# A change to a kernel

A Trainium2 kernel in raw Bass. Each change is traced through the code before it is run; then its result is given, and at the end why.

## The inputs

From the reference program:

~~~python
kernel_name = 'mk_gnn_resnorm_d2_gnn_r64_11d99d'
~~~

The reference program's inputs, by name, type and shape:

~~~text
x: float32 [50000, 256]
src: int32 [25000]
dst: int32 [25000]
edge_weight: float32 [25000]
node_vec: float32 [50000]
L0_gnn_W_mean: float32 [256, 256]
L0_gnn_b_mean: float32 [256]
L0_gnn_W_ego: float32 [256, 128]
L0_gnn_b_ego: float32 [128]
L0_gnn_W_nb: float32 [256, 128]
L0_gnn_b_nb: float32 [128]
L0_gnn_gate_weight: float32 []
L0_gnn_gate_bias: float32 []
L1_gnn_W1: float32 [4, 256, 256]
L1_gnn_b1: float32 [4, 256]
L1_gnn_W2: float32 [4, 256, 64]
L1_gnn_b2: float32 [4, 64]
L1_gnn_A1: float32 [4, 129, 129]
L1_gnn_ab1: float32 [4, 129]
L1_gnn_A2: float32 [4, 129, 1]
L1_gnn_ab2: float32 [4, 1]
~~~

## The kernel

This version passes the check below. Parts that the changes do not touch are left out, as marked.

~~~python
import numpy as np
import concourse.bass as bass
from concourse import mybir
from contextlib import ExitStack
F32, F32R, F16 = mybir.dt.float32, mybir.dt.float32r, mybir.dt.float16
BF16, I32 = mybir.dt.bfloat16, mybir.dt.int32
ALU, ACT = mybir.AluOpType, mybir.ActivationFunctionType
AX = mybir.AxisListType
P, D = 128, 256
HEADS, HID, FEAT = 4, 256, 64
ATT = 2 * FEAT + 1
EPS = 1e-5
HALF = 5
# ... lines 14 to 20 left out
    def wait(self, back=0):
# ... lines 22 to 25 left out
        per = self.base + self.n - first
# ... lines 27 to 59 left out
def build(nc, x, src, dst, edge_weight, node_vec, W_mean, b_mean, W_ego, b_ego, W_nb, b_nb, gate_weight,
          gate_bias, W1, b1, W2, b2, A1, ab1, A2, ab2, out):
    N, E = x.shape[0], src.shape[0]
    NT = N // P
    ITER = NT // (2 * HALF)
    assert ITER * 2 * HALF == NT
# ... lines 66 to 68 left out
    assert N < 1 << 16
    NCH = ET // CHUNK
    with ExitStack() as ctx:
# ... lines 72 to 84 left out
        hc_tab = nc.dram_tensor("hc_tab", [N + P, 2, U], F32).ap()
# ... lines 86 to 125 left out
        nv = sb("nv", [P, NT + 1])
        gates = sb("gates", [P, NT + 1, 3])
# ... lines 128 to 163 left out
        with nc.Block() as block:
            @block.sync
            def _(sp):
                n = [0]
                def load(dst_, src_):
                    sp.dma_start(dst_, src_).then_inc(in_sem, 16)
                    n[0] += 1
                for to, vec in ((tmp_i[:, 0, :], src), (tmp_i[:, 1, :], dst), (ew[:, :], edge_weight)):
                    sp.dma_start(to[:, 0:EC], vec[0:P * EC].rearrange("(p t) -> p t", p=P)).then_inc(key_sem, 16)
                load(nv[:, 0:NT], node_vec[0:P * NT].rearrange("(p t) -> p t", p=P))
                sp.wait_ge(const_ready, 1)
                for to, vec in ((tmp_i[:, 0, :], src), (tmp_i[:, 1, :], dst), (ew[:, :], edge_weight)):
                    sp.dma_start(to[0:ER, EC:ET], vec[P * EC:E].unsqueeze(1)).then_inc(key_sem, 16)
                load(nv[:, NT:NT + 1], node_vec[N - P:N].unsqueeze(1))
# ... lines 178 to 188 left out
            def _(pool):
# ... lines 190 to 192 left out
                hop.done(g.memset(tmp_i[:, 0, EC:ET], N))
# ... lines 194 to 213 left out
            def _(act):
# ... lines 215 to 244 left out
                rest = N - P * NT
                act.dma_start(hc_tab[P * NT:N, 0, :], zero_row[0:rest, :]).then_inc(c_zeroed, 16)
                act.dma_start(hc_tab[N:N + P, :, :], zero_row[:, :].unsqueeze(1).to_broadcast([P, 2, U]))\
# ... lines 248 to 332 left out
        TEN = 2 * HALF
        XB = 3
        X = [tmp(f"X{s}", [P, HALF, D]) for s in range(XB)]
        H = [tmp(f"H{s}", [P, HALF, U]) for s in range(2)]
        O = [tmp(f"O{s}", [P, HALF, D]) for s in range(2)]
# ... lines 338 to 347 left out
        o_out = [sem(f"o_out{s}") for s in range(2)]
# ... lines 349 to 351 left out
        mv_done, var_ready, sd_ready, r_done, nb_ready, o_done = (sem(n) for n in (
            "mv_done", "var_ready", "sd_ready", "r_done", "nb_ready", "o_done"))
        x_main = x[0:P * NT].rearrange("(p t) d -> p t d", p=P)
        c_main = hc_tab[0:P * NT].rearrange("(p t) two d -> p t two d", p=P)
        h_main = hc_tab[0:P * NT].rearrange("(p t) two d -> p t two d", p=P)
        o_main = out[0:P * NT].rearrange("(p t) d -> p t d", p=P)
        PAIRS = ET // 2
        rec2 = tmp("rec2", [P, ET, 4])
        oh = tmp("oh", [P, TEN, 2 * DIG], F16)
        hist = tmp("hist", [P, 2 * DIG])
        scan = tmp("scan", [P, 2 * DIG])
        first_at = tmp("first_at", [P, 2 * DIG])
        SR = 5
        sel = tmp("sel", [P, SR, CHUNK])
        sel_row = tmp("sel_row", [P, SR, CHUNK])
        sel_i = tmp("sel_i", [P, SR, 2, CHUNK], I32)
        idx1 = tmp("idx1", [P, SR, CHUNK], I32)
        junk = tmp("junk", [P, 2, 2, DIG])
        first_low = tmp("first_low", [P, 2 * DIG])
        BANKS = ((4, 6), (5, 7))
        FORTH = (earlier16, rest16, ones16, ident16, earlier_up, rest_down)
        BACK = (earlier_back, rest_back, ones_back, ident_back, up_back, down_back)
        STREAMS = (FORTH, BACK)
        FOLD = P * PAIRS
        first_ready, look_b = sem("first_ready"), sem("look_b")
        pair_ready, look_a, sel_a, sel_b, conv_done, conv_shifted, idx_ready, folded = (sem(n) for n in (
            "pair_ready look_a sel_a sel_b conv_done conv_shifted idx_ready folded").split())
        rec_out = [sem(f"rec_out{b}") for b in range(SR)]
        rec_in = sem("rec_in")
        CHUNKS_IN = [len(range(b, NCH, SR)) for b in range(SR)]
        RS = 16
        SLOTS = [len(range(q, ET, RS)) for q in range(RS)]
        BIG = float(1 << 20)
        ends = tmp("ends", [P, ET])
        in_head = tmp("in_head", [P, ET])
        count = tmp("count", [P, ET])
        all_one = tmp("all_one", [P, ET])
        row_a = tmp("row_a", [P, ET])
        row_b = tmp("row_b", [P, ET])
        own_row = tmp("own_row", [P, 1])
        goes_on = tmp("goes_on", [P, 1])
        xg = [tmp(f"xg{q}", [P, D]) for q in range(RS)]
        AC = 8
        acc = [tmp(f"acc{q}", [P, D]) for q in range(AC)]
        cn = [tmp(f"cn{q}", [P, U]) for q in range(RS)]
        AR = 4
        accT = [tmp(f"accT{b}", [P, 2, D]) for b in range(AR)]
        carry = tmp("carry", [P, D])
        head_c = tmp("head_c", [P, U])
        carry_c = tmp("carry_c", [P, U])
        deg_all = tmp("deg_all", [P, 2])
        tab_ready, dve3 = sem("tab_ready"), sem("dve3")
        xg_in = [sem(f"xg_in{q}") for q in range(RS // 2)]
        cn_out = [sem(f"cn_out{q}") for q in range(RS // 2)]
        acc_ready, turned, turned_out, prod_ready, cn_ready = (sem(n) for n in (
            "acc_ready", "turned", "turned_out", "prod_ready", "cn_ready"))
        first_turned, mask_ready, carry_ready, carry_out, head_in, fix_ready, fix_out = (sem(n) for n in (
            "first_turned", "mask_ready", "carry_ready", "carry_out", "head_in", "fix_ready", "fix_out"))
        LASTR = (ET - 1) % AC
        PUT_LAG = 13
        SORT1, SORT2, TABLES, SUMS, FIX = 1, 111, 221, 223, 382
        PER = {SUMS: 7}
        NODE, PRODS = (1, 2, 3), (5, 6, 7)
        LEAD_X, LAG_P, LATE = 4, 2, 2
        def tiles_of(now, begin, late=0):
            w = now - begin - late
            return range(PER[begin] * w // TEN, PER[begin] * (w + 1) // TEN) if w >= 0 else ()
        def pairs(j, i, begin):
            s = j * TEN + i - begin
            return s, s % TEN, s // TEN
        def rounds(eng, round_):
            for j in range(ITER):
                round_(j)
        with nc.Block() as block:
            @block.sync
            def _(sp):
                def load(h):
                    if h >= XB:
                        sp.wait_ge(a_done, (h - XB + 1) * HALF)
                    if h < 2 * ITER:
                        sp.dma_start(X[h % XB][:, :, :], x_main[:, h * HALF:(h + 1) * HALF, :])\
                            .then_inc(x_in[h % XB], 16)
                    else:
                        sp.dma_start(X[h % XB][:, 0, :], x[N - P:N]).then_inc(x_in[h % XB], 16)
                def store(j, s):
# ... lines 437 to 446 stand in the diff
                                 zero_row[:, :].unsqueeze(1).to_broadcast([P, hi - lo, U])).then_inc(c_zeroed, 16)
                def half(j, s, clears):
                    if 2 * j + s + XB <= 2 * ITER:
                        load(2 * j + s + XB)
                    store(j, s)
                    if clears and s == 0:
                        clear(j)
                for h in range(XB):
                    load(h)
                for s in range(2):
# ... lines 457 to 476 stand in the diff
            def _(pool):
                g = nc.gpsimd
                last = pool.to_reg(N - 1)
                last_half = pool.to_reg(2 * (N + P) - 1)
                def sort_pass(k, source, table):
                    def place(c, b):
                        pool.wait_ge(idx_ready, c + (1 + k * NCH))
                        pool.sem_inc(pool_hop, 1)
                        for q in range(CHUNK):
                            t = q // 2 * PAIRS + c * 2 + q % 2
                            g.indirect_dma_start(out=table,
                                                 out_offset=bass.IndirectOffsetOnAxis(idx1[:, b, q:q + 1], 0),
                                                 in_=source[:, t, :], in_offset=None).then_inc(rec_out[b], 16)
                    for c in range(NCH):
                        place(c, c % SR)
                    for b in range(SR):
                        pool.wait_ge(rec_out[b], (k + 1) * CHUNKS_IN[b] * 64)
                sort_pass(0, rec, rec_mid)
                g.dma_start(rec2[:, :, :], rec_mid.rearrange("(p t) f -> p t f", p=P)).then_inc(rec_in, 16)
                pool.wait_ge(rec_in, 16)
                sort_pass(1, rec2, rec_tab)
                flat = rec_tab.rearrange("(p t) f -> p t f", p=P)
                g.dma_start(rec[:, :, :], flat).then_inc(rec_in, 16)
                with nc.allow_non_contiguous_dma(reason="one key for each partition"):
                    g.dma_start(edge_key[0:P - 1, 0:1], flat[1:P, 0, 0:1]).then_inc(rec_in, 16)
                    g.dma_start(edge_key[1:P, 1:2], flat[0:P - 1, ET - 1, 0:1]).then_inc(rec_in, 16)
                pool.wait_ge(c_zeroed, 16 * (CLEARS + 2))
                pool.wait_ge(tab_ready, 1)
                def fetch(t, q):
                    if q % 2 == 0:
                        if after(t, RS):
                            pool.wait_ge(acc_ready, t - (RS - 2))
                        pool.sem_inc(pool_hop, 1)
                    g.indirect_dma_start(out=xg[q % RS][:, :], out_offset=None, in_=x,
                                         in_offset=bass.IndirectOffsetOnAxis(idx_s[:, t, 0:1], 0))\
                        .then_inc(xg_in[q // 2], 16)
                def put(t, q):
                    if q % 2 == 0:
                        pool.wait_ge(cn_ready, t + 2)
                        pool.sem_inc(pool_hop, 1)
                    g.indirect_dma_start(out=hc_halves, out_offset=bass.IndirectOffsetOnAxis(idx_s[:, t, 2:3], 0),
                                         in_=cn[q][:, :], in_offset=None, bounds_check=last_half, oob_is_err=False)\
                        .then_inc(cn_out[q // 2], 16)
                for t in range(ET + PUT_LAG):
                    if t >= PUT_LAG:
                        put(t - PUT_LAG, (t - PUT_LAG) % RS)
                    if t < ET:
                        fetch(t, t % RS)
                for r in range(RS // 2):
                    pool.wait_ge(cn_out[r], (SLOTS[2 * r] + SLOTS[2 * r + 1]) * 16)
                g.dma_start(head_c[:, :], hc_tab[N:N + P, 0, :]).then_inc(head_in, 16)
                pool.wait_ge(fix_ready, 1)
                g.indirect_dma_start(out=hc_halves, out_offset=bass.IndirectOffsetOnAxis(fix_i[:, 0:1], 0),
                                     in_=carry_c[:, :], in_offset=None, bounds_check=last_half, oob_is_err=False)\
                    .then_inc(fix_out, 16)
                pool.wait_ge(fix_out, 16)
            @block.scalar
            def _(act):
                a = nc.scalar
                def copy_x(p):
                    act.wait_ge(xt_ready, p + 1)
                    if p >= XR:
                        act.wait_ge(p_ready, 2 * (p - XR) + 2)
                    many = min(2, NT + 1 - 2 * p)
                    a.activation(xT[p % XR][:, 0:many, :], bank[0][:, 0:many * D].rearrange("p (t d) -> p t d", t=many),
                                 ACT.Copy).then_inc(xt_copied, 1)
                def seed(t):
                    if t >= 3:
                        act.wait_ge(h_done, t - 2)
                    elif t == 0:
                        act.wait_ge(opened, 1)
                    a.activation(bank[NODE[t % 3]][:, :], bias_all[:, :], ACT.Copy).then_inc(seeded, 1)
                def select(k, s, w, r):
                    act.wait_ge(look_b, s + (1 + k * PAIRS))
                    if w % 2 == 0 and (k or after(s, TEN)):
                        act.wait_ge(conv_done, (r * SR + w // 2 - SR + 1 + k * NCH) * 2)
                    act.sem_inc(act_hop, 1)
                    q = w % 2 * 2 + 1
                    a.activation(junk[:, 1, w % 2, :], bank[BANKS[w % 2][1]][:, 0:DIG], ACT.Relu,
                                 accum_out=sel[:, w // 2, q:q + 1]).then_inc(sel_b, 1)
                def root(t0, s, n):
                    act.wait_ge(var_ready, t0 + 1)
                    a.activation(sd_s[:, s * HALF:s * HALF + n], var_s[:, s * HALF:s * HALF + n], ACT.Sqrt)\
                        .then_inc(sd_ready, 1)
                def norm(t, half, i):
                    s, k = i // HALF, i % HALF
                    act.wait_ge(nb_ready, half + 1)
                    if after(t, TEN) and k == 0:
# ... lines 565 to 570 stand in the diff
                        act.wait_ge(prod_ready, 2 * (p - AR) + 2)
                    a.activation(accT[p % AR][:, :, :], bank[4][:, :].rearrange("p (t d) -> p t d", t=2), ACT.Copy)\
                        .then_inc(turned_out, 1)
                def main_part(t):
                    act.wait_ge(prod_ready, t + 1)
                    if t >= RS:
                        act.wait_ge(cn_out[t % RS // 2], t // RS * 32)
                    a.activation(cn[t % RS][:, :], bank[PRODS[t % 3]][:, 0:U], ACT.Copy, scale=row_b[:, t:t + 1])\
                        .then_inc(cn_ready, 1)
                def sums(p):
                    if p < PAIRS:
                        copy_sum(p)
                    if LAG_P <= p < PAIRS + LAG_P:
                        main_part(2 * (p - LAG_P))
                        main_part(2 * (p - LAG_P) + 1)
                def side(j, i):
                    now = j * TEN + i
                    for k, begin in enumerate((SORT1, SORT2)):
                        if begin <= now < begin + PAIRS:
                            select(k, *pairs(j, i, begin))
                    for p in tiles_of(now, SUMS, LATE):
                        sums(p)
                    if now == FIX + 1:
                        act.wait_ge(carry_ready, 1)
                        a.activation(carry[:, :], bank[4][:, 0:D], ACT.Copy).then_inc(carry_out, 1)
                    if now == FIX + 3:
                        act.wait_ge(turned, PAIRS + 1)
                        a.activation(accT[0][:, 0, :], bank[5][:, 0:D], ACT.Copy).then_inc(turned_out, 1)
                def round_(j):
                    for i in range(TEN):
                        t = j * TEN + i
                        if t + 2 <= NT:
                            seed(t + 2)
                        if t % 2 == 0 and t + LEAD_X <= NT:
                            copy_x((t + LEAD_X) // 2)
                        if later(j):
                            if i == 2:
                                root(j * 2 - 1, 1, HALF)
                            if i < HALF - 1:
                                norm(t - (TEN - 1), j * 2 - 2, i + 1)
                            elif i < TEN - 1:
                                norm(t - (TEN - 1), j * 2 - 1, i + 1)
                        if i == 7:
                            root(j * 2, 0, HALF)
                        if i == TEN - 1:
                            norm(j * TEN, j * 2, 0)
                        side(j, i)
                for p in range(LEAD_X // 2):
                    copy_x(p)
                seed(0)
                seed(1)
                rounds(act, round_)
                root(ITER * 2 - 1, 1, HALF)
                for k in range(1, TEN):
                    norm(NT - TEN + k, ITER * 2 - 2 + k // HALF, k)
                root(ITER * 2, 0, 1)
                norm(NT, ITER * 2, 0)
            @block.vector
            def _(dve):
                v = nc.vector
                st = Steps(dve, dve3)
                def first(t, i):
                    s, k = i // HALF, i % HALF
                    dve.wait_ge(p_ready, t + 1)
                    if after(t, TEN):
                        dve.wait_ge(o_done, t - (TEN - 1))
                        if k == 0:
                            dve.wait_ge(h_out[s], (t - i) // TEN * 16 if isinstance(t, int) else hround[0] * 16)
                    if k == 0:
                        many = HALF if not isinstance(t, int) or t < NT else 1
                        v.tensor_copy(H[s][:, 0:many, D:D + 3], gates[:, bass.ds(t, many), :])
                    v.scalar_tensor_tensor(out=H[s][:, k, 0:D], in0=bank[NODE[t % 3]][:, 0:D],
                                           scalar=gates[:, bass.ds(t, 1), 1], in1=X[t // HALF % XB][:, k, :], op0=ALU.mult,
                                           op1=ALU.add).then_inc(a_done, 1)
                def add(t, i):
                    s, k = i // HALF, i % HALF
                    dve.wait_ge(a_done, t + 1)
                    v.scalar_tensor_tensor(out=H[s][:, k, 0:D], in0=bank[NODE[t % 3]][:, D:2 * D],
                                           scalar=gates[:, bass.ds(t, 1), 2], in1=H[s][:, k, 0:D], op0=ALU.mult,
                                           op1=ALU.add).then_inc(h_done, 1)
                def stat(t, i):
                    s, k = i // HALF, i % HALF
                    dve.wait_ge(h_done, t + 1)
                    v.bn_stats(stats[:, i, :], H[s][:, k, 0:D]).then_inc(s_done, 1)
                def variances(t_end, half, s, n):
                    dve.wait_ge(s_done, t_end)
                    dve.sem_inc(dve_hop, 1)
                    for k in range(n):
                        ins = v.bn_aggr(mv[:, s * HALF + k, :], stats[:, s * HALF + k, :])
                    ins.then_inc(mv_done, 1)
                    dve.wait_ge(mv_done, half + 1)
                    v.tensor_scalar(var_s[:, s * HALF:s * HALF + n], mv[:, s * HALF:s * HALF + n, 1], 1.0 + EPS,
                                    EPS * EPS, ALU.mult, ALU.add).then_inc(var_ready, 1)
                def scales(half, s, n):
                    sl = slice(s * HALF, s * HALF + n)
# ... lines 666 to 694 left out
                def pair_digits(k, s, w):
                    if k or after(s, TEN):
                        dve.wait_ge(look_b, s - 5 + k * PAIRS)
                    for h in range(2):
                        ins = v.tensor_scalar(oh[:, w, h * DIG:(h + 1) * DIG], iota_d[:, :],
                                              dig[:, k, bass.ds(s + (w % 2 * (PAIRS - 1) + h), 1)], None, ALU.is_equal)
                    ins.then_inc(pair_ready, 1)
                def select(k, s, w):
# ... lines 703 to 705 left out
                    v.scalar_tensor_tensor(out=junk[:, 0, w % 2, :], in0=iota_d[:, :],
                                           scalar=dig[:, k, bass.ds(s + w % 2 * (PAIRS - 1), 1)],
# ... lines 708 to 755 left out
                def tables():
# ... lines 757 to 761 left out
                    st.done(v.tensor_scalar(own_row[:, :], iota_p[:, :], 2.0, float(2 * N), ALU.mult, ALU.add))
# ... lines 763 to 766 left out
                    st.done(v.tensor_scalar(pad_neg[:, :], key, float(N), None, ALU.is_ge))
                    st.done(v.tensor_copy(idx_s[:, :, 0], rec[:, :, 1]))
                    st.done(v.tensor_scalar(idx_s[:, :, 1], key, float(N - 1), None, ALU.min))
# ... lines 770 to 835 left out
                def run_sum(t, q, n):
# ... lines 837 to 841 left out
                    v.scalar_tensor_tensor(out=acc[t % AC][:, :], in0=acc[(t - 1) % AC][:, :],
                                           scalar=same[:, bass.ds(t, 1)], in1=xg[q][:, :], op0=ALU.mult,
# ... lines 844 to 864 left out
                def round_(j):
                    hround[0] = j
                    for i in range(TEN):
                        first(j * TEN + i, i)
                        if i == 0 and later(j):
                            stat(j * TEN - 1, TEN - 1)
                            variances(j * TEN, j * 2 - 1, 1, HALF)
                        elif i:
                            stat(j * TEN + (i - 1), i - 1)
                        add(j * TEN + i, i)
                        if i == 2 and later(j):
                            scales(j * 2 - 1, 1, HALF)
                        if i == 5:
                            variances(j * TEN + HALF, j * 2, 0, HALF)
                        if i == 7:
                            scales(j * 2, 0, HALF)
                        side(j, i)
                rounds(dve, round_)
                stat(NT - 1, TEN - 1)
                variances(NT, ITER * 2 - 1, 1, HALF)
                scales(ITER * 2 - 1, 1, HALF)
                hround[0] = ITER
                first(NT, 0)
                add(NT, 0)
                stat(NT, 0)
                variances(NT + 1, ITER * 2, 0, 1)
                scales(ITER * 2, 0, 1)
            @block.tensor
            def _(pe):
                t_ = nc.tensor
                def turn(p):
                    if p:
                        pe.wait_ge(xt_copied, p)
                    for t in range(2 * p, min(2 * p + 2, NT + 1)):
                        h, k = t // HALF, t % HALF
# ... lines 900 to 940 left out
                def sort_step(k, s, w, r):
                    if isinstance(s, int) and s == 0:
                        start_places(k)
                    elif after(s, 2):
# ... lines 945 to 999 left out
                def round_(j):
                    for i in range(TEN):
                        t = j * TEN + i
                        product(t)
                        if t % 2 == 0 and t + LEAD_X <= NT:
# ... lines 1005 to 1012 left out
                product(NT)
# ... lines 1014 to 1043 left out
        with nc.Block() as block:
            @block.gpsimd
            def _(pool):
                g = nc.gpsimd
                def fetch(u, s):
# ... lines 1049 to 1052 left out
                    g.tensor_copy(u_idx[:, s, :, :], idx_s[:, bass.ds(u * 2, 2), :]).then_inc(u_full, 1)
                    pool.wait_ge(u_full, u + 1)
                    pool.sem_inc(pool_hop, 1)
                    for b in range(2):
                        g.indirect_dma_start(out=u_hc[s][:, b, :], out_offset=None, in_=hc_rows,
                                             in_offset=bass.IndirectOffsetOnAxis(u_idx[:, s, b, 1:2], 0))\
                            .then_inc(u_in[s], 16)
                        g.indirect_dma_start(out=u_hc[s][:, 2 + b, :], out_offset=None, in_=hc_rows,
                                             in_offset=bass.IndirectOffsetOnAxis(u_idx[:, s, b, 0:1], 0))\
# ... lines 1062 to 1076 left out
            def _(sp):
                def keep_x(u, s):
                    sp.wait_ge(v_x, u * 4 + 4)
                    sp.dma_start(edge_tab[bass.ds(u * 2, 2), :, 0:D].rearrange("b p d -> p b d"),
                                 u_x[s][:, 0:2, :]).then_inc(x_out[s], 16)
                def keep_f(u, s):
                    sp.wait_ge(f_ready, u * 2 + 2)
                    sp.dma_start(edge_tab[bass.ds(u * 2, 2), :, D:2 * D].rearrange("b p d -> p b d"),
                                 feat[s][:, :, :]).then_inc(f_out[s], 16)
                skewed(sp, US, 2, [(keep_f, 4), (keep_x, 0)])
                for s in range(2):
                    sp.wait_ge(x_out[s], US // 2 * 16)
                    sp.wait_ge(f_out[s], US // 2 * 16)
# ... lines 1090 to 1151 left out
            def _(dve):
# ... lines 1153 to 1197 left out
                def dots(u, s, b):
# ... lines 1199 to 1201 left out
                    for k in range(2):
                        o = k * (AB // 2)
                        v.scalar_tensor_tensor(out=att[:, o:o + AB // 2], in0=a1e[:, o:o + AB // 2],
                                               scalar=rec[:, bass.ds(u * 2 + b, 1), 2], in1=bank[6 + k][:, 0:AB // 2],
# ... lines 1206 to 1212 left out
                    if b:
                        dve.wait_ge(dots_done, u * 8 + 8)
                        v.tensor_copy(score[:, bass.ds(u * 2, 2), :], d_slot[:, :, :]).then_inc(sc_done, 1)
# ... lines 1216 to 1344 left out
        with nc.Block() as block:
            @block.sync
            def _(sp):
                def load(u, s):
                    if u >= RING:
                        sp.wait_ge(z_seeded, u - (RING - 1))
                        sp.wait_ge(val_ready, u - (RING - 1))
                    sp.dma_start(er[s][:, :, :], edge_tab[bass.ds(u * 2, 2)].rearrange("b p d -> p b d"))\
# ... lines 1353 to 1355 left out
            def _(pool):
                g = nc.gpsimd
                last = pool.to_reg(N - 1)
                pool.wait_ge(mx_ready, 1)
                g.partition_all_reduce(mxa[:, :], mx[:, :], P, bass.bass_isa.ReduceOp.max).then_inc(mxa_ready, 1)
                pool.wait_ge(at_ready, 1)
                g.indirect_dma_start(out=fix_e[:, :], out_offset=None, in_=pair_rows,
                                     in_offset=bass.IndirectOffsetOnAxis(fix_at[:, :], 0)).then_inc(fix_x_in, 16)
                def put(t, q):
# ... lines 1365 to 1367 left out
                    g.indirect_dma_start(out=out, out_offset=bass.IndirectOffsetOnAxis(idx_s[:, t, 3:4], 0),
# ... lines 1369 to 1372 left out
                g.indirect_dma_start(out=out, out_offset=bass.IndirectOffsetOnAxis(fix_i[:, 1:2], 0),
# ... lines 1374 to 1379 left out
            def _(act):
# ... lines 1381 to 1383 left out
                def seed(u, s):
# ... lines 1385 to 1387 left out
                    elif u == 0:
# ... lines 1389 to 1391 left out
                def choose(u, s):
                    if after(u, 2):
                        act.wait_ge(head_used, u * 2 - 2)
                    for k in range(2):
                        a.activation(pick[u % 2 * 2 + k][:, :], ident[:, :], ACT.Copy,
                                     scale=head_end[:, bass.ds(u * 2 + k, 1)]).then_inc(pick_ready, 1)
# ... lines 1398 to 1415 left out
            def _(dve):
# ... lines 1417 to 1462 left out
                def weigh(u, s):
# ... lines 1464 to 1467 left out
                    v.tensor_tensor(val[s][:, :, :].rearrange("p b (h f) -> p b h f", h=HEADS),
                                    er[s][:, :, D:2 * D].rearrange("p b (h f) -> p b h f", h=HEADS),
                                    wgt[:, bass.ds(u * 2, 2), :].unsqueeze(3).to_broadcast([P, 2, HEADS, FEAT]),
                                    ALU.mult).then_inc(val_ready, 1)
                def add(u, s):
# ... lines 1473 to 1476 left out
                    for k in range(2):
# ... lines 1478 to 1480 left out
                        v.scalar_tensor_tensor(out=agg[s][:, k, :], in0=last_, scalar=same[:, bass.ds(u * 2 + k, 1)],
# ... lines 1482 to 1586 left out
~~~

## The check

Each version is built for the chip and then run in the instruction-level simulator with its race detector on. The run must end, and the outputs must be finite and agree with the reference within bounds. A version can fail by a data race, a semaphore race, a deadlock, NaN or inf, wrong values, a read of memory that it has not written, or a refusal by the build. The simulator fills memory that was never written with NaN and refuses most reads of bytes that still belong to an earlier tile. The race detector takes semaphore waits and drains, with what follows from them, as order. Queue order serves between TensorE's matmuls and transposes, except in the row-tile case below; on another engine it does not order a compute instruction's write after an earlier compute instruction's read, whatever the distance. It also counts as data races, when nothing orders them, two engines on one PSUM bank and 32-partition quadrant, reads included; two matmuls from different row tiles of one tiling mode into one bank and quadrant; and two Pool instructions in which different Q7 cores both read or both write the same 16 partitions, the cores being counted from each operand's start partition. A wait on an engine's compute instruction covers its earlier compute instructions. Most reads of SBUF or PSUM bytes last written under another tensor's name are refused, padding included.

## Change 1, to the kernel above

~~~diff
--- before.py
+++ after.py
@@ -437,10 +437,6 @@
                     sp.wait_ge(h_done, j * TEN + (s + 1) * HALF)
                     sp.dma_start(h_main[:, bass.ds(j * TEN + s * HALF, HALF), 1, :], H[s][:, :, :])\
                         .then_inc(h_out[s], 16)
-                def store_o(j, s):
-                    sp.wait_ge(o_done, j * TEN + (s + 1) * HALF)
-                    sp.dma_start(o_main[:, bass.ds(j * TEN + s * HALF, HALF), :], O[s][:, :, :])\
-                        .then_inc(o_out[s], 16)
                 def clear(j):
                     lo, hi = j * NT // CLEARS, (j + 1) * NT // CLEARS
                     sp.dma_start(c_main[:, lo:hi, 0, :],
@@ -457,20 +453,14 @@
                     half(0, s, True)
                 for j in range(1, ITER - 1):
                     for s in range(2):
-                        store_o(j - 1, s)
                         half(j, s, j < CLEARS)
                 for s in range(2):
-                    store_o(ITER - 2, s)
                     half(ITER - 1, s, False)
-                for s in range(2):
-                    store_o(ITER - 1, s)
                 for s in range(2):
                     sp.wait_ge(h_out[s], 16 * ITER)
                     sp.wait_ge(o_out[s], 16 * ITER)
                 sp.wait_ge(h_done, NT + 1)
                 sp.dma_start(hc_tab[N - P:N, 1, :], H[0][:, 0, :]).then_inc(h_out[0], 16)
-                sp.wait_ge(o_done, NT + 1)
-                sp.dma_start(out[N - P:N], O[0][:, 0, :]).then_inc(o_out[0], 16)
                 sp.wait_ge(h_out[0], 16 * ITER + 16)
                 sp.wait_ge(o_out[0], 16 * ITER + 16)
             @block.gpsimd
@@ -565,6 +555,12 @@
                         act.wait_ge(o_out[s], (half - s) * 8)
                     a.activation(O[s][:, k, :], H[s][:, k, 0:D], ACT.Identity, bias=nb_s[:, i:i + 1],
                                  scale=r_s[:, i:i + 1]).then_inc(o_done, 1)
+                    if t == NT:
+                        act.wait_ge(o_done, NT + 1)
+                        act.dma_start(out[N - P:N], O[0][:, 0, :]).then_inc(o_out[0], 16)
+                    elif k == HALF - 1:
+                        act.wait_ge(o_done, t + 1)
+                        act.dma_start(o_main[:, t - k:t + 1, :], O[s][:, :, :]).then_inc(o_out[s], 16)
                 def copy_sum(p):
                     act.wait_ge(turned, p + 1)
                     if p >= AR:
~~~

### Trace

1. The diff, in its order.
- Hunk 1 removes `store_o` from the sync queue: reads of `O[s]`, writes of `o_main`, increments of `o_out[s]`, and the wait on `o_done`.
- Hunk 2 removes its calls for rounds 0 to ITER-1. It also removes the sync wait `o_done >= NT + 1` and the store `out[N - P:N]` from `O[0]`.
- Hunk 3 adds stores to `norm` on the scalar queue. At k == HALF-1 five tiles of `O[s]` go to `o_main`, and at t == NT `O[0][:, 0, :]` goes to `out[N - P:N]`. Both wait on `o_done` and increment `o_out`.

2. Indices of the half stores. In `round_(j)`, `i < HALF - 1` calls `norm(t - (TEN - 1), j * 2 - 2, i + 1)`. For j = 1, i = 3 this gives t = 4, i = 4, s = 0, k = 4, so the slice is `o_main[:, 0:5, :]`. For j = 1, i = 8 it gives t = 9, argument 9, s = 1, k = 4 and slice 5:10. In a middle round j = 20, i = 3, t is 194 and the slice is 190:195. The tail loop `for k in range(1, TEN)` passes NT-6 with k = 4 and NT-1 with k = 9, giving NT-10:NT-5 and NT-5:NT. Each destination is [128, 5, 256], as is `O[s][:, :, :]`. Every half is stored once: 2·ITER stores, ITER on each `o_out[s]`.

3. Is the data in `O[s]` complete when the DMA is issued? Calls of `norm` ascend in t, each raising `o_done` by one, so tile t raises it to t+1. `act.wait_ge(o_done, t + 1)` stands before the half store, and `act.wait_ge(o_done, NT + 1)` before the last one. A wait on the last activation covers the four before it. The source read is ordered, and the waits are met by activations already issued, so there is no self-deadlock.

4. Can a slot of `O` be rewritten under a store in flight? At k == 0 and t >= TEN the kept line is `act.wait_ge(o_out[s], (half - s) * 8)`. For half 2, s = 0 it waits 16, exactly one store. For half 3, s = 1 it also waits 16. For half 2·ITER-1, s = 1 it waits 16·(ITER-1). For the last tile, half 2·ITER, s = 0, it waits 16·ITER. The writer always waits for the previous store of its own slot, so the `O` buffers close.

5. Do two stores on one `o_out[s]` blur a count? Store n+1 on slot s is issued after the activation that waited for 16·n on that semaphore, so increments of neighbouring stores cannot mix. On sync, `sp.wait_ge(o_out[s], 16 * ITER)` can run when `o_out[0]` is already above 16·ITER, because the final store is now on another queue. That final store starts only after act itself saw 16·ITER, so only the earlier increments reach the threshold. The later wait for `16 * ITER + 16` has the final store as its only remaining source. The counts close.

6. Can the sync queue now block anything? It keeps `load`, `store` and `clear`, with waits on `a_done`, `h_done` and later `h_out` and `o_out`. Its `o_out` waits come after all its per-round stores. The act stores behind those counts need only `norm`, whose chain is `nb_ready` and `o_done`. DVE's `first(NT, 0)` needs `h_out[0]` at 16·ITER, which sync issued before its tail waits. No cycle shows in the printed lines.

7. Are the operands legal for the scalar queue? A plain DMA from SBUF to DRAM issued by ACT is ordinary HWDGE use. `O` and `out` meet in the same form as the old sync stores, and neither cast nor accumulate is shown. That closes legality.

8. Now the DRAM side. Which rows of `out` do the stores name? `o_main = out[0:P * NT].rearrange("(p t) d -> p t d", p=P)` makes row p·NT + t. The final store writes rows N-128 to N-1. With `rest = N - P * NT` smaller than 128, N-128 is below 128·NT, so the final range includes at least row 128·NT-1. That row is p = 127, t = NT-1. It belongs to the last s = 1 half store, slice NT-5:NT. As an illustration, NT = 390 and N = 50000 would give final rows 49872 to 49999. Partition 127 of the last s = 1 store would be rows 49915 to 49919, all inside.

9. What ordered these two writes before? The removed final store stood behind the sync loop `for s in range(2)` with `sp.wait_ge(o_out[s], 16 * ITER)`, which waited for both slots. Those waits remain on sync, but the final store has left that queue.

10. What orders them after the change? On act the last instructions are: `norm(NT - 1, 2·ITER - 1, 9)`, whose store to `o_main[:, NT-5:NT, :]` increments `o_out[1]`; then `root(ITER * 2, 0, 1)`; then `norm(NT, ITER * 2, 0)`. The last call waits on `nb_ready`, then `o_out[0] >= 16·ITER`, then `o_done >= NT + 1`. With s = 0 it never waits for `o_out[1]`. The highest act wait on `o_out[1]` is 16·(ITER-1), before the last s = 1 store is issued.

11. Could another path carry completion of that store to act? `o_done` counts activations, not DMA. `var_ready` in `root` comes from DVE statistics. DVE's printed waits in `first` are on `p_ready`, `o_done` and `h_out`. Sync does wait for `o_out[1]` at 16·ITER, but everything it issues afterwards raises `h_out[0]` to 16·ITER + 16, a value no printed wait of act or DVE uses. The body of `scales`, which presumably raises `nb_ready`, is left out. Nothing printed gives it an `o_out` wait.

12. Does sharing the act queue order the two DMAs? The Trainium skill's DMA page says two DMAs through one engine are not ordered: writes may finish out of order, nothing orders across the 16 engines, and the completion semaphore is the ordering available. The half store and the final store name the same DRAM bytes with no such wait between them. The s = 0 half stores also overlap the final range when enough rows are shared, but 16·ITER on `o_out[0]` covers them. Earlier s = 1 stores are covered by 16·(ITER-1). Only the last s = 1 store is open.

13. Would wrong values show instead? Both stores carry a normalised result for the same node, so the numbers may agree whichever lands last. The conflict is still two unordered writes of one DRAM region. It depends on the missing edge, not on which data wins.

14. Weighing. Slot reuse, counts, slices and progress all close. The one fault found is the write-write overlap on `out` between `o_main[:, NT-5:NT, :]` and `out[N - P:N]`, ordered formerly by the sync wait on `o_out[1]` and now by nothing printed. The overlap holds for every N, since rest < 128. The forecast is a data race in DRAM at the end of the node phase.

Verdict before the run: it fails with a data race (chance of passing: 6 in 100).

### Result

The version failed with a data race.

~~~text
RaceCondition: Single-core race (core 0)
WRITE(out_x) without proper synchronization with prior op WRITE(out_x) that updates o_out1 to 624, but this WRITE only waited on o_out1 >= 608. Both are SDMA packets (numbered per (queue, engine) ring, over the whole run, in the order their producers registered them): prior is packets on HWDGE queue of Activation (qActDynamicHW) engines 0,1,2,3,4,5,6,7,8,9,10,11,12,13,14,15 (#105 on engine 0); current is packets on HWDGE queue of Activation (qActDynamicHW) engines 0,1,2,3,4,5,6,7,8,9,10,11,12,13,14,15 (#106 on engine 0): the two DMAs spray these bytes over their engines differently (or the sim [cut]
Prior Instruction I-7263 : ACT DMACopy wait:S[o_done]>=390 out=[dt.float32@out_x_set+98560:[[99840, 128], [1, 1280]]] in=[dt.float32@O1_set:[[1280, 128], [1, 1280]]] queue=qActDynamicHW mode=Copy oob_is_err=True cce_op=AluOpType.bypass single_packet=False ant_dge_precooked=True  update:S[o_out1]+=16
Current Instruction I-7270 : ACT DMACopy wait:S[o_done]>=391 out=[dt.float32@out_x_set+12767232:[[256, 128], [1, 256]]] in=[dt.float32@O0_set:[[1280, 128], [1, 256]]] queue=qActDynamicHW mode=Copy oob_is_err=True cce_op=AluOpType.bypass single_packet=False ant_dge_precooked=True  update:S[o_out0]+=16
~~~

## Trying a fix

Steps 8 to 10 found it: I-7263 is the last s = 1 half store, raising `o_out1` to 624 = 16·ITER; I-7270, the final store, follows only 608. The engine remark is cut. The moved final store needs `o_out[1]` at 16·ITER on act.

~~~diff
--- before.py
+++ after.py
@@ -557,4 +557,5 @@
                                  scale=r_s[:, i:i + 1]).then_inc(o_done, 1)
                     if t == NT:
+                        act.wait_ge(o_out[1], 16 * ITER)
                         act.wait_ge(o_done, NT + 1)
                         act.dma_start(out[N - P:N], O[0][:, 0, :]).then_inc(o_out[0], 16)
~~~

The ITER stores on `o_out[1]` are all issued by act before this wait, so it can be met and covers the last of them. The kept k == 0 wait already covers the s = 0 stores at 16·ITER. The final store raises only `o_out[0]`, after the counts that sync waits for, so no semaphore race is expected. No memory is added. A left-out use of `o_out` or `o_done` is the remaining risk, and a small one. Chance of passing: 94 in 100.

The patched version passed the check.

The run confirms that the added wait on `o_out[1]` closes the race and that the check finds no second fault behind it; the patched version was not run on a chip. The patch cures the fault and keeps every store from `O` on the scalar queue. It gives up only the overlap in time of the final store with the last s = 1 half store. The forecast's "after the counts that sync waits for" fits 16·ITER; sync's later 16·ITER + 16 includes that store's own increment.

## Why change 1 failed

The rule comes from the Trainium skill's DMA page: a wait on the first DMA's completion semaphore orders a second one, and sharing a queue does not order a write after an earlier write. Before the change, sync waited for both slots of `o_out` ahead of the final store.

On a chip the two writes are likewise unordered. Both carry the same nodes' results, likely equal, but the code computing them is partly left out, so harm to the output is unsettled (not run).

The trace in hindsight. Steps 9, 10 and 12 decided it, and they hold. Step 8's illustrative NT = 390 and N = 50000 match the message's offsets and counts.

Step 11 rested on the left-out body of `scales`; the message settles it, since it reports a wait on `o_out1` of only 608. Step 6 leaves `norm`'s own wait on `o_out[s]` out of its chain; stores that act issued earlier meet that wait, so no cycle comes of it. Step 13's doubt about equal values stays open. Step 12's claim that slot 0 is covered agrees with half 78, s = 0, which waits for 624, and the patched version passed with a wait added for slot 1 alone.

To carry over. When a DMA store moves to another engine's queue, list every completion wait that stood before it on the old queue. Where its DRAM rows overlap an earlier store, check that the new queue waits for that store's full count, or for a signal that follows such a wait, even where the store came from a different buffer slot.
